# Rescheduling of the expert-rank matmul and its placement step within the software-pipelined attention and routing loop

A Trainium2 kernel in raw Bass, reviewed for correctness before it was run.

## The reference

~~~python
import numpy as np
import jax
import jax.numpy as jnp
def _softmax(x, axis=-1):
    return jax.nn.softmax(x, axis=axis)
def _gelu(x):
    return jax.nn.gelu(x, approximate=True)
def _silu(x):
    return jax.nn.silu(x)
def _sigmoid(x):
    return jax.nn.sigmoid(x)
def _layernorm(x, axis=-1, eps=1e-05):
    m = jnp.mean(x, axis=axis, keepdims=True)
    v = jnp.var(x, axis=axis, keepdims=True)
    return (x - m) / jnp.sqrt(v + eps)
def _scatter_add(tgt, idx, src, axis=0):
    return tgt.at[idx].add(src)
def _segment_sum(src, seg, n):
    return jax.ops.segment_sum(src, seg, n)
kernel_name = 'mk_xattn_ffn_d1_seqx_r4_dd53a2'
def setup_inputs(seed: int=0):
    np.random.seed(seed)
    _w = jnp.asarray
    def _rec_inputs():
        import jax
        import jax.numpy as jnp
        _rk = jax.random.key(seed)
        x = -0.0005207 + 1.001 * jax.random.normal(jax.random.fold_in(_rk, 1), (16, 100, 256), jnp.float32)
        _lenS = 100 - jax.random.randint(jax.random.fold_in(_rk, 7), (16,), 0, max(1, 100 // 4) + 1, jnp.int32)
        _lenS2 = 361 - jax.random.randint(jax.random.fold_in(_rk, 8), (16,), 0, max(1, 361 // 4) + 1, jnp.int32)
        _ctx_1024P = jax.random.normal(jax.random.fold_in(_rk, 11), (16, 16, 256), jnp.float32)
        _ctx_1024c = jax.random.dirichlet(jax.random.fold_in(_rk, 511), 0.3 * jnp.ones((16,), jnp.float32), (16, 361))
        _ctx_1024t = jnp.einsum('bsk,bkd->bsd', _ctx_1024c, _ctx_1024P)
        _ctx_1024t = _ctx_1024t * jax.lax.rsqrt(jnp.mean(jnp.square(_ctx_1024t)) + 1e-12) * 0.953939
        ctx_1024 = -0.000514642 + 1.00011 * (_ctx_1024t + 0.3 * jax.random.normal(jax.random.fold_in(_rk, 611), (16, 361, 256), jnp.float32))
        return (x, ctx_1024)
    x, ctx_1024 = _rec_inputs()
    def _L0_xattn_setup():
        import jax, jax.numpy as jnp
        import numpy as np
        EMBED_DIM = 256
        NUM_HEADS = 16
        HEAD_DIM = EMBED_DIM // NUM_HEADS
        WINDOW = 64
        def apply_rope(x):
            B, H, S, d = x.shape
            half = d // 2
            pos = jnp.arange(S, dtype=x.dtype)
            freqs = 1.0 / 10000.0 ** (jnp.arange(half, dtype=x.dtype) / half)
            ang = pos[:, None] * freqs[None, :]
            cos, sin = (jnp.cos(ang), jnp.sin(ang))
            x1, x2 = (x[..., :half], x[..., half:])
            return jnp.concatenate([x1 * cos - x2 * sin, x1 * sin + x2 * cos], axis=-1)
        def _forward(query, key, value, q_w, q_b, k_w, k_b, v_w, v_b, o_w, o_b):
            B, S_q, D = query.shape
            S_k = key.shape[1]
            H, d, W = (NUM_HEADS, HEAD_DIM, WINDOW)
            q = (query @ q_w.T + q_b).reshape(B, S_q, H, d).transpose(0, 2, 1, 3)
            k = (key @ k_w.T + k_b).reshape(B, S_k, H, d).transpose(0, 2, 1, 3)
            v = (value @ v_w.T + v_b).reshape(B, S_k, H, d).transpose(0, 2, 1, 3)
            q = apply_rope(q) * d ** (-0.5)
            k = apply_rope(k)
            q_pos = jnp.arange(S_q)[:, None]
            offsets = jnp.arange(-W, 1)[None, :]
            idx = q_pos + offsets
            local_mask = (idx < 0) | (idx >= S_k)
            gidx = jnp.clip(idx, 0, S_k - 1)
            k_win = k[:, :, gidx, :]
            v_win = v[:, :, gidx, :]
            scores = jnp.einsum('bhqd,bhqwd->bhqw', q, k_win)
            mask = local_mask[None, None, :, :]
            scores = jnp.where(mask, -jnp.inf, scores)
            m = jnp.max(scores, axis=-1, keepdims=True)
            m = jnp.where(jnp.isfinite(m), m, 0.0)
            e = jnp.exp(scores - m)
            denom = jnp.sum(e, axis=-1, keepdims=True)
            probs = jnp.where(denom > 0, e / jnp.where(denom > 0, denom, 1.0), 0.0)
            ctx = jnp.einsum('bhqw,bhqwd->bhqd', probs, v_win)
            ctx = ctx.transpose(0, 2, 1, 3).reshape(B, S_q, D)
            return ctx @ o_w.T + o_b
        key = jax.random.key(seed)
        ks = jax.random.split(key, 12)
        B, S, D = (1, 512, EMBED_DIM)
        scale = 1.0 / np.sqrt(D)
        inp = {'query': jax.random.normal(ks[0], (B, S, D), jnp.float32), 'key': jax.random.normal(ks[1], (B, S, D), jnp.float32), 'value': jax.random.normal(ks[2], (B, S, D), jnp.float32), 'q_w': jax.random.normal(ks[3], (D, D), jnp.float32) * scale, 'q_b': jax.random.normal(ks[4], (D,), jnp.float32) * 0.01, 'k_w': jax.random.normal(ks[5], (D, D), jnp.float32) * scale, 'k_b': jax.random.normal(ks[6], (D,), jnp.float32) * 0.01, 'v_w': jax.random.normal(ks[7], (D, D), jnp.float32) * scale, 'v_b': jax.random.normal(ks[8], (D,), jnp.float32) * 0.01, 'o_w': jax.random.normal(ks[9], (D, D), jnp.float32) * scale, 'o_b': jax.random.normal(ks[10], (D,), jnp.float32) * 0.01}
        return inp
    _L0_xattn_all = _L0_xattn_setup()
    _L0_xattn_in = {k: v for k, v in _L0_xattn_all.items() if k in ('q_w', 'q_b', 'k_w', 'k_b', 'v_w', 'v_b', 'o_w', 'o_b')}
    del _L0_xattn_all
    def _L0_ffn_setup():
        import jax, jax.numpy as jnp
        import numpy as np
        TOP_K = 2
        key = jax.random.key(seed)
        ks = jax.random.split(key, 5)
        B, S, H, I, E = (4, 512, 256, 1024, 8)
        scale_hi = (2.0 / (H + I)) ** 0.5
        scale_he = (2.0 / (H + E)) ** 0.5
        return {'x': jax.random.normal(ks[0], (B, S, H), dtype=jnp.float32), 'router_w': jax.random.normal(ks[1], (E, H), dtype=jnp.float32) * scale_he, 'gate_w': jax.random.normal(ks[2], (E, I, H), dtype=jnp.float32) * scale_hi, 'up_w': jax.random.normal(ks[3], (E, I, H), dtype=jnp.float32) * scale_hi, 'down_w': jax.random.normal(ks[4], (E, H, I), dtype=jnp.float32) * scale_hi}
    _L0_ffn_all = _L0_ffn_setup()
    _L0_ffn_in = {k: v for k, v in _L0_ffn_all.items() if k in ('router_w', 'gate_w', 'up_w', 'down_w')}
    del _L0_ffn_all
    return {'x': x, 'ctx_1024': ctx_1024, 'L0_xattn_q_w': _L0_xattn_in['q_w'], 'L0_xattn_q_b': _L0_xattn_in['q_b'], 'L0_xattn_k_w': _L0_xattn_in['k_w'], 'L0_xattn_k_b': _L0_xattn_in['k_b'], 'L0_xattn_v_w': _L0_xattn_in['v_w'], 'L0_xattn_v_b': _L0_xattn_in['v_b'], 'L0_xattn_o_w': _L0_xattn_in['o_w'], 'L0_xattn_o_b': _L0_xattn_in['o_b'], 'L0_ffn_router_w': _L0_ffn_in['router_w'], 'L0_ffn_gate_w': _L0_ffn_in['gate_w'], 'L0_ffn_up_w': _L0_ffn_in['up_w'], 'L0_ffn_down_w': _L0_ffn_in['down_w']}
def reference(x, ctx_1024, L0_xattn_q_w, L0_xattn_q_b, L0_xattn_k_w, L0_xattn_k_b, L0_xattn_v_w, L0_xattn_v_b, L0_xattn_o_w, L0_xattn_o_b, L0_ffn_router_w, L0_ffn_gate_w, L0_ffn_up_w, L0_ffn_down_w):
    import jax
    import jax.numpy as jnp
    def _L0_xattn_ref(query, key, value, q_w, q_b, k_w, k_b, v_w, v_b, o_w, o_b):
        import jax, jax.numpy as jnp
        import numpy as np
        EMBED_DIM = 256
        NUM_HEADS = 16
        HEAD_DIM = EMBED_DIM // NUM_HEADS
        WINDOW = 64
        def apply_rope(x):
            B, H, S, d = x.shape
            half = d // 2
            pos = jnp.arange(S, dtype=x.dtype)
            freqs = 1.0 / 10000.0 ** (jnp.arange(half, dtype=x.dtype) / half)
            ang = pos[:, None] * freqs[None, :]
            cos, sin = (jnp.cos(ang), jnp.sin(ang))
            x1, x2 = (x[..., :half], x[..., half:])
            return jnp.concatenate([x1 * cos - x2 * sin, x1 * sin + x2 * cos], axis=-1)
        def _forward(query, key, value, q_w, q_b, k_w, k_b, v_w, v_b, o_w, o_b):
            B, S_q, D = query.shape
            S_k = key.shape[1]
            H, d, W = (NUM_HEADS, HEAD_DIM, WINDOW)
            q = (query @ q_w.T + q_b).reshape(B, S_q, H, d).transpose(0, 2, 1, 3)
            k = (key @ k_w.T + k_b).reshape(B, S_k, H, d).transpose(0, 2, 1, 3)
            v = (value @ v_w.T + v_b).reshape(B, S_k, H, d).transpose(0, 2, 1, 3)
            q = apply_rope(q) * d ** (-0.5)
            k = apply_rope(k)
            q_pos = jnp.arange(S_q)[:, None]
            offsets = jnp.arange(-W, 1)[None, :]
            idx = q_pos + offsets
            local_mask = (idx < 0) | (idx >= S_k)
            gidx = jnp.clip(idx, 0, S_k - 1)
            k_win = k[:, :, gidx, :]
            v_win = v[:, :, gidx, :]
            scores = jnp.einsum('bhqd,bhqwd->bhqw', q, k_win)
            mask = local_mask[None, None, :, :]
            scores = jnp.where(mask, -jnp.inf, scores)
            m = jnp.max(scores, axis=-1, keepdims=True)
            m = jnp.where(jnp.isfinite(m), m, 0.0)
            e = jnp.exp(scores - m)
            denom = jnp.sum(e, axis=-1, keepdims=True)
            probs = jnp.where(denom > 0, e / jnp.where(denom > 0, denom, 1.0), 0.0)
            ctx = jnp.einsum('bhqw,bhqwd->bhqd', probs, v_win)
            ctx = ctx.transpose(0, 2, 1, 3).reshape(B, S_q, D)
            return ctx @ o_w.T + o_b
        return _forward(query, key, value, q_w, q_b, k_w, k_b, v_w, v_b, o_w, o_b)
    def _L0_ffn_ref(x, router_w, gate_w, up_w, down_w):
        import jax, jax.numpy as jnp
        import numpy as np
        TOP_K = 2
        B, S, H = x.shape
        E = router_w.shape[0]
        xf = x.reshape(-1, H)
        logits = xf @ router_w.T
        probs = jax.nn.softmax(logits, axis=-1)
        topk_p, topk_i = jax.lax.top_k(probs, TOP_K)
        topk_p = topk_p / topk_p.sum(axis=-1, keepdims=True)
        def body(out, inputs):
            e, gw, uw, dw = inputs
            sel = topk_i == e
            mask = sel.any(axis=-1)
            w_tok = (topk_p * sel).sum(axis=-1)
            cnt = mask.sum().astype(xf.dtype)
            mean_w = jnp.where(cnt > 0, w_tok.sum() / jnp.maximum(cnt, 1.0), 0.0)
            h = jax.nn.silu(xf @ gw.T) * (xf @ uw.T)
            eo = h @ dw.T
            out = out + mask[:, None].astype(xf.dtype) * eo * mean_w
            return (out, None)
        out0 = jnp.zeros_like(xf)
        out, _ = jax.lax.scan(body, out0, (jnp.arange(E), gate_w, up_w, down_w))
        return out.reshape(B, S, H)
    x = x + _L0_xattn_ref(_layernorm(x, axis=-1), ctx_1024, ctx_1024, L0_xattn_q_w, L0_xattn_q_b, L0_xattn_k_w, L0_xattn_k_b, L0_xattn_v_w, L0_xattn_v_b, L0_xattn_o_w, L0_xattn_o_b)
    x = x + _L0_ffn_ref(_layernorm(x, axis=-1), L0_ffn_router_w, L0_ffn_gate_w, L0_ffn_up_w, L0_ffn_down_w)
    return x
_drawn_inputs = setup_inputs
def setup_inputs(seed=0):
    import zlib
    import numpy as np
    out = dict(_drawn_inputs(seed))
    spreads = {}
    factors = {'L0_xattn_q_b': 8.0, 'L0_xattn_k_b': 22.411, 'L0_xattn_v_b': 2.942, 'L0_xattn_o_b': 4.195}
    for name, (base, spread) in spreads.items():
        noise = np.random.default_rng([zlib.crc32(name.encode()), seed]).standard_normal(out[name].shape)
        drawn = base * np.exp(spread * noise) if base else spread * noise
        out[name] = jnp.asarray(drawn.astype(out[name].dtype))
    for name, factor in factors.items():
        out[name] = (out[name] * factor).astype(out[name].dtype)
    return out
~~~

## The kernel before

This version passed the check below.

Parts that the change does not touch are left out, as marked.

~~~python
from contextlib import ExitStack
import numpy as np
import concourse.bass as bass
from concourse import mybir
F32 = mybir.dt.float32
F32R = mybir.dt.float32r
BF16 = mybir.dt.bfloat16
I32 = mybir.dt.int32
U32 = mybir.dt.uint32
ALU = mybir.AluOpType
ACT = mybir.ActivationFunctionType
AX = mybir.AxisListType
B, S, D = 16, 100, 256
H, DH, WINDOW = 16, 16, 64
E, FF, TOPK = 8, 1024, 2
EPS = 1e-5
TOK = B * S
P = 128
DC = D // P
HC = H // DC
FC = FF // P
NPAIR = B // 2
PT = 2 * S
QH = 4
NQ = 2 * H // QH
TILE = 128
MAXT = -(-TOK // TILE)
REGION = MAXT * TILE + TILE
RW = D + 1
MAXTILES = TOPK * TOK // TILE + E
NEG = -1e30
HF = FC // 2
HALF = FF // 2
THIRDS = 3
WT = DC * FF
WC = 512
CH = WT // WC
WCH = THIRDS * CH
WE = THIRDS * WT
FIELD = 6
assert MAXTILES < 1 << FIELD
C_ID, C_TRI, C_ONE, C_MASK = 0, 128, 256, 384
C_ROPE = C_MASK + S
C_PAR = C_ROPE + 4 * S
C_EXP = C_PAR + 2
C_BASE = C_EXP + E
C_TAIL = C_BASE + E
C_THR = C_TAIL + E
C_LT = C_THR + E * (MAXT - 1)
C_ALL = C_LT + (E + 1) * E
def shape_constants():
# ... lines 52 to 71 left out
    c[:, C_THR:C_LT] = np.tile(TILE * np.arange(1, MAXT), E)
# ... lines 73 to 77 left out
def build(nc, x, ctxT, wT, bT, brow, rwT, ffw, consts, rownum, out):
    ctx = ExitStack()
    with ctx:
        def sb(name, shape, dt=F32):
            return ctx.enter_context(nc.sbuf_tensor(name, shape, dt))
        def bank(name):
            return ctx.enter_context(nc.psum_tensor(name, [P, 512], F32))
        def sem(name):
            return ctx.enter_context(nc.semaphore(name))
        att_ctx = ctx.enter_context(ExitStack())
        def att_sb(name, shape, dt=F32):
            return att_ctx.enter_context(nc.sbuf_tensor(name, shape, dt))
        slots = nc.dram_tensor("slots", (E * REGION, RW), F32, kind="Internal").ap()
# ... lines 91 to 344 left out
        def _(pe):
            def quad(n):
                return n // (H // QH), n % (H // QH)
            def scores(i, n):
                N = NQ * i + n
# ... lines 350 to 367 left out
                    pe.wait_ge(s_pTc, N)
                for h in range(QH):
                    m = pe.transpose(b_pt[0:S, h * S:(h + 1) * S], probs[:, N % 3, h, :], ident[0:S, 0:S])
                m.then_inc(s_pT, 1)
            def values(N):
                i, n = divmod(N, NQ)
                b, s = quad(n)
                c = s * QH // HC
                pe.wait_ge(s_pTc, N + 1)
                if n == 0:
                    pe.wait_ge(s_vc, i + 1)
                if s == 0 and 2 * i + b:
                    pe.wait_ge(s_att, 2 * i + b)
                for g in range(QH // 2):
                    j = (s * QH % HC) // 2 + g
                    m = pe.matmul(b_pv[32 * j:32 * j + 32, c * PT:(c + 1) * PT],
                                  v_sb[:, i % 2, b, c * P + 32 * j:c * P + 32 * j + 32],
                                  probsT[:, N % 3, 2 * g:2 * g + 2, :],
                                  start=True, stop=True)
                m.then_inc(s_pv, 1)
            def xn_transpose(i):
                pe.wait_ge(s_xn, i + 1)
                small_free()
                for b in range(2):
                    for c in range(DC):
                        m = pe.transpose(b_small[:, (2 * c + b) * S:(2 * c + b + 1) * S],
                                         xn[:, b, c * P:(c + 1) * P], ident[0:S, 0:S])
                m.then_inc(s_xnT, 1)
                small_use(s_xnTc, i + 1)
            last_small = []
            def small_free():
                if last_small:
                    pe.wait_ge(*last_small[0])
            def small_use(s, v):
                last_small[:] = [(s, v)]
            def project(i, w, rhs, done):
                for c in range(DC):
                    for k in range(DC):
                        m = pe.matmul(b_proj[:, c * PT:(c + 1) * PT], w[:, k, c * P:(c + 1) * P], rhs(k),
                                      start=(k == 0), stop=(k == DC - 1))
                m.then_inc(done, 1)
            def k_project(i):
                if i == 0:
                    pe.wait_ge(s_wk, 32)
                pe.wait_ge(s_ctx[min(i, 2)], 16)
                if i >= 1:
                    pe.wait_ge(s_vc, i)
                project(i, wk, lambda k: ctx_all[:, k, tokens(i)], s_k)
            def q_project(i):
                if i == 0:
                    pe.wait_ge(s_w, 16 * 5)
                pe.wait_ge(s_xnTc, i + 1)
                pe.wait_ge(s_kc, i + 1)
                project(i, wq, lambda k: xnT[:, k, :], s_q)
            def v_project(i):
                pe.wait_ge(s_qc, i + 1)
                for b in range(2):
                    for k in range(DC):
                        t = i * PT + b * S
                        m = pe.matmul(b_proj[0:S, b * D:(b + 1) * D], ctx_all[:, k, t:t + S], wv[:, k, :],
                                      start=(k == 0), stop=(k == DC - 1))
                m.then_inc(s_v, 1)
            def den_transpose(r):
                pe.wait_ge(s_rx, r + 1)
                small_free()
                for c in range(DC):
                    m = pe.transpose(b_small[:, c * S:(c + 1) * S],
                                     rdenx[:, c * HC:(c + 1) * HC, :].rearrange("p h d -> p (h d)"),
                                     ident[0:S, 0:S])
                m.then_inc(s_rT, 1)
                small_use(s_rTc, r + 1)
            def o_project(r):
                i, b = divmod(r, 2)
                pe.wait_ge(s_att, r + 1)
                if b == 0 and i:
                    pe.wait_ge(s_x2, i)
                for k in range(DC):
                    m = pe.matmul(b_o[0:S, b * D:(b + 1) * D], att[:, b, k, :], wo[:, k, :],
                                  start=(k == 0), stop=(k == DC - 1))
                m.then_inc(s_o, 1)
            def x2_transpose(i):
                pe.wait_ge(s_xr, i + 1)
                small_free()
                for b in range(2):
                    for c in range(DC):
                        m = pe.transpose(b_small[:, (2 * b + c) * S:(2 * b + c + 1) * S],
                                         xrow[:, i % 2, b, c * P:(c + 1) * P], ident[0:S, 0:S])
                m.then_inc(s_x2T, 1)
                small_use(s_x2Tc, i + 1)
            def route_logits(i):
                pe.wait_ge(s_x2Tc, i + 1)
                small_free()
                for b in range(2):
                    for c in range(DC):
                        m = pe.matmul(b_small[0:S, b * E:(b + 1) * E], xn2T[:, b, c, :], rw_sb[:, c, :],
                                      start=(c == 0), stop=(c == DC - 1))
                m.then_inc(s_lg, 1)
                small_use(s_lgc, i + 1)
            def ranks(i):
                pe.wait_ge(s_ch, i + 1)
                small_free()
                o = b_small[0:S, 0:2 * E]
                pe.matmul(o, tri_bf[0:S, 0:S], chosen[:, :, :].rearrange("p b e -> p (b e)"),
                          start=True, stop=False)
                pe.matmul(o, ones_bf[0:S, 0:S], before[:, 0:2, :].rearrange("p b e -> p (b e)"),
                          start=False, stop=True).then_inc(s_rk, 1)
                small_use(s_rkc, i + 1)
            pe.wait_ge(s_cst, 16)
            pe.wait_ge(s_setup, 4)
            for i in range(-1, NPAIR + 2):
                cur, nxt, prv, old = 0 <= i < NPAIR, i + 1 < NPAIR, 0 <= i - 1 < NPAIR, 0 <= i - 2
                for n in range(NQ):
                    N = NQ * i + n
                    for m in ((N - 4,) if n % 4 == 0 else (N - 3,) if n % 4 == 2 else ()):
                        if 0 <= m < NQ * NPAIR:
                            values(m)
                    if cur:
                        scores(i, n)
                    if n == 2 and prv:
                        den_transpose(2 * i - 1)
                    if n == 5 and old:
                        ranks(i - 2)
                    if 0 <= N - 2 < NQ * NPAIR:
                        probs_transpose(N - 2)
                    if n == 0 and prv:
                        o_project(2 * i - 2)
                    if n == 0 and old:
                        x2_transpose(i - 2)
                    if n == (0 if i < 0 else 1) and nxt:
                        k_project(i + 1)
                    if n == 1 and nxt:
                        xn_transpose(i + 1)
                    if n == 3 and nxt:
                        q_project(i + 1)
                    if n == 3 and prv:
                        o_project(2 * i - 1)
                    if n == 5 and nxt:
                        v_project(i + 1)
                    if n == 6 and cur:
                        den_transpose(2 * i)
                    if n % 4 in (0, 1) and 0 <= N - 3 < NQ * NPAIR:
                        values(N - 3)
                    if n == 2 and old:
                        route_logits(i - 2)
            pe.wait_ge(s_ch, NPAIR)
            small_free()
            pe.matmul(b_small[:, 0:E], ones_bf[0:S, :], before[:, 2, :],
                      start=True, stop=True).then_inc(s_cnt, 1)
            pe.wait_ge(s_wacc, 1)
            pe.matmul(b_o[:, 0:E], cst[0:S, C_ONE:C_ONE + P], wacc[:, :],
                      start=True, stop=True).then_inc(s_wsum, 1)
            def tile_transpose(t):
                pe.wait_ge(s_in, 16 * (t + 1))
                for c in range(DC):
                    m = pe.transpose(b_xt[:, c * TILE:(c + 1) * TILE], xin[:, c * P:(c + 1) * P], ident)
                m.then_inc(s_xt, 1)
            def three_products(o, pairs_of_parts):
                n = len(pairs_of_parts)
                for k, (lh, ll, rh, rl) in enumerate(pairs_of_parts):
                    pe.matmul(o, lh, rh, start=(k == 0), stop=False)
                    pe.matmul(o, lh, rl, start=False, stop=False)
                    m = pe.matmul(o, ll, rh, start=False, stop=(k == n - 1))
                return m
            def hidden(par, half):
                for which, banks, done in ((0, b_gate, s_gate), (1, b_up, s_up)):
                    wh, wl = wpart(w_hi[par])[which], wpart(w_lo[par])[which]
                    cols = slice(half * HALF, (half + 1) * HALF)
                    three_products(banks[half][:, :], [(x_hi[:, c, :], x_lo[:, c, :], wh[:, c, cols], wl[:, c, cols])
                                                       for c in range(DC)]).then_inc(done, 1)
            def hidden_transpose(t, half):
                pe.wait_ge(s_h, 2 * t + half + 1)
                for f in range(HF):
                    m = pe.transpose(b_ht[half][:, f * TILE:(f + 1) * TILE],
                                     h_sb[:, half, f * P:(f + 1) * P], ident)
                m.then_inc(s_ht, 1)
            def project_down(par, t, half):
                pe.wait_ge(s_hlo, 2 * t + half + 1)
                wh, wl = wpart(w_hi[par])[2], wpart(w_lo[par])[2]
                for f in range(half * HF, (half + 1) * HF):
                    for k, (left, right) in enumerate(((h_hi, wh), (h_hi, wl), (h_lo, wh))):
                        m = pe.matmul(b_y[:, 0:D], left[:, f, :], right[:, f, :],
                                      start=(f == 0 and k == 0), stop=(f == FC - 1 and k == 2))
                m.then_inc(s_down, 1)
            def step(t, par, split_down, next_par, next_split, following):
                hidden_transpose(t, 0)
                hidden(par, 1)
                with ExitStack() as s:
                    if following is not None:
                        s.enter_context(pe.If(following))
                    tile_transpose(t + 1)
                pe.wait_ge(s_wlo, split_down)
                pe.wait_ge(s_y, t + 1)
                project_down(par, t, 0)
                hidden_transpose(t, 1)
                with ExitStack() as s:
                    if following is not None:
                        s.enter_context(pe.If(following))
                    pe.wait_ge(s_wlo, next_split)
                    pe.wait_ge(s_xlo, t + 2)
                    hidden(next_par, 0)
                project_down(par, t, 1)
            pe.wait_ge(s_first, 1)
            tile_transpose(0)
            pe.wait_ge(s_wlo, WCH)
            pe.wait_ge(s_xlo, 1)
            hidden(0, 0)
            with pe.Fori(0, E // 2) as ep:
                for par in range(2):
                    e = 2 * ep + par
                    lo, hi, end, _, following = tiles_of(pe, e)
                    split = pe.to_reg(WCH * (e + 1))
                    split_next = pe.to_reg(WCH * (e + 1) + 2 * CH)
                    with pe.If(end - lo), pe.Fori(lo, end) as t:
                        step(t, par, split, par, split, None)
                    step(end, par, split, 1 - par, split_next, following)
        @block.scalar
        def _(act_e):
            a = act_e
            a.dma_start(attw[:, 1], wT[:, 1]).then_inc(s_wk, 16)
            a.dma_start(attb[:, :, :], bT).then_inc(s_wk, 16)
            a.dma_start(attw[:, 0], wT[:, 0]).then_inc(s_w, 16)
            a.dma_start(biasrow[:, :, :], brow).then_inc(s_w, 16)
            a.dma_start(attw[:, 2:4], wT[:, 2:4]).then_inc(s_w, 16)
            a.dma_start(rw_sb[:, :, :], rwT).then_inc(s_w, 16)
            a.dma_start(rows_sb[:, :], rownum).then_inc(s_w, 16)
            def evac_proj(i, which, ready, done):
                a.wait_ge(ready, i + 1)
                if i >= 1:
                    a.wait_ge(s_krot if which else s_qrot, i)
                for c in range(DC):
                    m = nc.scalar.activation(proj[:, which, 2 * c:2 * c + 2, :],
                                             b_proj[:, c * PT:(c + 1) * PT].rearrange("p (b s) -> p b s", b=2),
                                             ACT.Identity, bias=attb[:, which, c:c + 1])
                m.then_inc(done, 1)
            def den_copy(r):
                a.wait_ge(s_rT, r + 1)
                if r >= 1:
                    a.wait_ge(s_att, r)
                nc.scalar.copy(rdenT[:, :, :].rearrange("p c s -> p (c s)"),
                               b_small[:, 0:DC * S]).then_inc(s_rTc, 1)
            a.wait_ge(s_wk, 32)
            for i in range(-1, NPAIR + 2):
                cur, nxt, prv = 0 <= i < NPAIR, i + 1 < NPAIR, 0 <= i - 1 < NPAIR
                for n in range(NQ):
                    N = NQ * i + n
                    if n == 2 and prv:
                        den_copy(2 * i - 1)
                    if 0 <= N - 2 < NQ * NPAIR:
                        M = N - 2
                        a.wait_ge(s_pT, M + 1)
                        if M >= 3:
                            a.wait_ge(s_pv, M - 2)
                        nc.scalar.copy(probsT[:, M % 3].rearrange("p h s -> p (h s)"),
                                       b_pt[0:S, 0:QH * S]).then_inc(s_pTc, 1)
                    if n == 6 and cur:
                        den_copy(2 * i)
                    if n == 1 and i == 1:
                        a.dma_start(w_raw[0][:, :], ffw[0]).then_inc(s_raw[0], 16)
                    if cur:
# ... lines 627 to 710 left out
        def _(v):
            V = nc.vector
# ... lines 713 to 751 left out
                link(V.tensor_tensor(sw, sw, bc(rope[:, 2 * which + 1:2 * which + 2, :], [P, 2 * DC, S]), ALU.mult))
                V.tensor_tensor(o, src, sw, ALU.add).then_inc(done, 1)
            def k_rotate(i):
                if i:
                    for q in s_kblk:
                        v.wait_ge(q, 16 * HC * i)
                rotate(i, 1, s_kc, krot[:, :, :], s_krot)
            def q_rotate(i):
                if i >= 2:
                    v.wait_ge(s_s, NQ * (i - 1))
                rotate(i, 0, s_qc, qrot[:, i % 2], s_qrot)
            def v_write(i):
                v.wait_ge(s_v, i + 1)
                if i >= 2:
                    v.wait_ge(s_pv, NQ * (i - 1))
                V.tensor_tensor(v_sb[:, i % 2], b_proj[0:S, 0:2 * D].rearrange("p (b d) -> p b d", b=2),
                                bc(biasrow[:, 0:1, :], [S, 2, D]), ALU.add).then_inc(s_vc, 1)
            def den(r):
                v.wait_ge(s_p, 4 * r + 4)
                link(V.reciprocal(rden[:, r % 2, :], psums[:, r % 2, :]))
                if r:
                    v.wait_ge(s_rT, r)
                V.tensor_copy(rdenx[:, :, :], bc(rden[:, r % 2, :].unsqueeze(2), [S, H, DH])).then_inc(s_rx, 1)
            def attend(r):
                b = r % 2
                v.wait_ge(s_pv, 4 * r + 4)
                v.wait_ge(s_rTc, r + 1)
                pv = b_pv[:, 0:DC * PT].rearrange("p (c h s) -> p c h s", c=DC, h=2)
                V.scalar_tensor_tensor(out=ev0[:, :, :], in0=pv[:, :, 0, :], scalar=cst[:, C_PAR:C_PAR + 1],
                                       in1=rdenT[:, :, :], op0=ALU.mult, op1=ALU.mult)
                link(V.scalar_tensor_tensor(out=ev1[:, :, :], in0=pv[:, :, 1, :],
                                            scalar=cst[:, C_PAR + 1:C_PAR + 2],
                                            in1=rdenT[:, :, :], op0=ALU.mult, op1=ALU.mult))
                if r >= 2:
                    v.wait_ge(s_o, r - 1)
                V.tensor_tensor(att[:, b], ev0[:, :, :], ev1[:, :, :], ALU.add).then_inc(s_att, 1)
            def residual(i):
                v.wait_ge(s_o, 2 * i + 2)
                xs = x_all[:, 2 * i:2 * i + 2, :]
                v.wait_ge(s_xob, i + 1)
                ins = V.tensor_tensor(xs, b_o[0:S, 0:2 * D].rearrange("p (b d) -> p b d", b=2), xs, ALU.add)
                ins.then_inc(s_x2, 1)
                v.wait_ge(s_x2, i + 1)
                norm_stats(xs, stats2, mv2, s_var2)
            def rows_write(i):
                v.wait_ge(s_rstd2, i + 1)
                if i >= 2:
                    v.wait_ge(s_scat[i % 2], 16 * TOPK * 2 * (i // 2))
                for b in range(2):
                    V.tensor_copy(xrow[:, i % 2, b, D:RW].bitcast(I32), rows_sb[0:S, 2 * i + b:2 * i + b + 1])
                    ins = V.tensor_scalar(xrow[:, i % 2, b, 0:D], x_all[:, 2 * i + b, :], mv2[:, b, 0:1],
                                          rstd2[:, b:b + 1], ALU.subtract, ALU.mult)
                ins.then_inc(s_xr, 1)
            def choose(i):
                v.wait_ge(s_lg, i + 1)
                V.tensor_copy(logits[:, :, :].rearrange("p b e -> p (b e)"), b_small[0:S, 0:2 * E]).then_inc(s_lgc, 1)
                v.wait_ge(s_lgc, i + 1)
                for b in range(2):
                    V.max(top[:, i, b, :], logits[:, b, :]).then_inc(dve, 1)
                    links[0] += 1
                v.wait_ge(dve, links[0])
                for b in range(2):
                    V.max_index(topi[:, b, :], top[:, i, b, :], logits[:, b, :]).then_inc(dve, 1)
                    links[0] += 1
            def choose_masks(i):
                v.wait_ge(dve, links[0])
                link(V.tensor_copy(choice[:, :, :].rearrange("p k b -> p b k"), topi[:, :, 0:TOPK]))
                m = sel[:, i]
                V.tensor_copy(before[:, 0, :], before[:, 2, :])
                link(V.tensor_tensor(m, bc(cst[0:S, C_EXP:C_EXP + E].unsqueeze(1), [S, 4, E]),
                                     bc(choice[:, :, :].rearrange("p k b -> p (k b)").unsqueeze(2), [S, 4, E]),
                                     ALU.is_equal))
            def choose_counts(i):
                m = sel[:, i]
                link(V.tensor_tensor(chosen[:, :, :], m[:, 0:2, :], m[:, 2:4, :], ALU.add))
                link(V.tensor_tensor(before[:, 1, :], before[:, 0, :], chosen[:, 0, :], ALU.add))
                V.tensor_tensor(before[:, 2, :], before[:, 1, :], chosen[:, 1, :], ALU.add).then_inc(s_ch, 1)
            def places(i):
                v.wait_ge(s_rk, i + 1)
                V.tensor_tensor(place[:, :, :], b_small[0:S, 0:2 * E].rearrange("p (b e) -> p b e", b=2),
                                bc(cst[0:S, C_BASE:C_BASE + E].unsqueeze(1), [S, 2, E]), ALU.add
                                ).then_inc(s_rkc, 1)
                v.wait_ge(s_rkc, i + 1)
                m = sel[:, i]
                for k in range(TOPK):
                    ins = V.tensor_tensor(placed[:, 2 * k:2 * k + 2, :], m[:, 2 * k:2 * k + 2, :], place[:, :, :], ALU.mult)
                link(ins)
                link(V.tensor_reduce(dest[:, :], placed[:, :, :], AX.X, ALU.add))
                if i >= 2:
                    v.wait_ge(s_scat[i % 2], 16 * TOPK * 2 * (i // 2))
                V.tensor_copy(desti[:, i % 2, :], dest[:, :]).then_inc(s_dest, 1)
            for n, free in enumerate((s_xt, s_id, s_down, s_idnow, s_scaled, s_scaled)):
                V.memset(credit[:, n:n + 1], 0.0).then_inc(free, 1)
            xn_stats(0)
            for i in range(-1, NPAIR + 2):
                cur, nxt, prv, old = 0 <= i < NPAIR, i + 1 < NPAIR, 0 <= i - 1 < NPAIR, 0 <= i - 2
                for n in range(NQ):
                    N = NQ * i + n
                    if cur:
                        v.wait_ge(s_s, N + 1)
                        if N >= 4:
                            v.wait_ge(s_p, N - 3)
                        V.tensor_reduce(negmax[:, N % 4, :],
                                        b_s[N % 3][0:S, 0:QH * S].rearrange("p (h s) -> p h s", h=QH),
                                        AX.X, ALU.max, negate=True).then_inc(s_max, 1)
                    if n == 0 and nxt:
                        xn_write(i + 1)
                    if n == 1 and prv:
                        den(2 * i - 1)
                    if n == 2 and prv:
                        attend(2 * i - 1)
                    if n == (0 if i < 0 else 2) and nxt:
                        k_rotate(i + 1)
                    if n == 3 and old:
                        choose(i - 2)
                        choose_masks(i - 2)
                    if n == 4 and old:
                        choose_counts(i - 2)
                    if n == 4 and nxt:
                        q_rotate(i + 1)
                    if n == 5 and old:
                        places(i - 2)
                    if n == 5 and cur:
                        den(2 * i)
                    if n == 5 and prv:
                        residual(i - 1)
                    if n == 6 and cur:
                        attend(2 * i)
                    if n == 6 and prv:
                        rows_write(i - 1)
                    if n == 7 and nxt:
                        if i < 0:
                            v.wait_ge(s_w, 16 * 5)
                        v_write(i + 1)
                    if n == 7 and i + 2 < NPAIR:
                        xn_stats(i + 2)
            V.tensor_tensor(delta[:, :, :].rearrange("p k t -> p t k"),
                            top[:, :, :, 0:TOPK].rearrange("p i b k -> p (i b) k"),
                            bc(top[:, :, :, 0:1].rearrange("p i b k -> p (i b) k"), [S, B, TOPK]),
                            ALU.subtract).then_inc(s_dl, 1)
            v.wait_ge(s_cnt, 1)
            link(V.tensor_copy(cnt[:, :], b_small[:, 0:E]))
            V.tensor_tensor(taili[:, :], cnt[:, :], cst[:, C_TAIL:C_TAIL + E], ALU.add).then_inc(s_tail, 1)
            link(V.tensor_tensor(over[:, :, :], bc(cnt[0:1, :].unsqueeze(2), [1, E, MAXT - 1]),
                                 cst[0:1, C_THR:C_LT].rearrange("p (e j) -> p e j", e=E), ALU.is_gt))
            link(V.tensor_reduce(ntile[:, :], over[:, :, :], AX.X, ALU.add))
            link(V.tensor_scalar(ntile1[:, :], ntile[:, :], 1.0, None, ALU.add))
            link(V.tensor_tensor(upto[:, :, :], bc(ntile1[:, :].unsqueeze(1), [1, E + 1, E]),
                                 cst[0:1, C_LT:C_ALL].rearrange("p (j e) -> p j e", e=E), ALU.mult))
            link(V.tensor_reduce(first_f[:, :], upto[:, :, :], AX.X, ALU.add))
            V.tensor_copy(first[:, :], first_f[:, :])
            V.tensor_scalar(more[:, :], cst[0:1, C_EXP:C_EXP + E], float(E - 1), None, ALU.is_lt)
            link(V.tensor_scalar(nsplit[:, :], ntile1[:, :], float(THIRDS), None, ALU.min))
            V.scalar_tensor_tensor(out=plan_a[:, :], in0=first_f[:, 1:E + 1], scalar=float(1 << FIELD),
                                   in1=first_f[:, 0:E], op0=ALU.mult, op1=ALU.add)
            link(V.tensor_tensor(mid[:, :], first_f[:, 0:E], nsplit[:, :], ALU.add))
            link(V.scalar_tensor_tensor(out=plan_b[:, :], in0=mid[:, :], scalar=float(1 << 2 * FIELD),
                                        in1=plan_a[:, :], op0=ALU.mult, op1=ALU.add))
            V.scalar_tensor_tensor(out=plan[:, :], in0=more[:, :], scalar=float(1 << 3 * FIELD),
                                   in1=plan_b[:, :], op0=ALU.mult, op1=ALU.add).then_inc(s_first, 1)
            link(V.tensor_scalar(cnt1[:, :], cnt[:, :], 1.0, None, ALU.max))
            link(V.reciprocal(crec[:, :], cnt1[:, :]))
            v.wait_ge(s_et, 1)
            link(V.tensor_tensor(esum[:, :], etop[:, 0, :], etop[:, 1, :], ALU.add))
            link(V.reciprocal(erec[:, :], esum[:, :]))
            link(V.tensor_tensor(wtop[:, :, :], etop[:, :, :], bc(erec[:, :].unsqueeze(1), [S, TOPK, B]), ALU.mult))
            for k in range(TOPK):
                ins = V.tensor_tensor(wsel[:, :, 2 * k:2 * k + 2, :], sel[:, :, 2 * k:2 * k + 2, :],
                                      bc(wtop[:, k, :].rearrange("p (i b) -> p i b", b=2).unsqueeze(3),
                                         [S, NPAIR, 2, E]), ALU.mult)
            link(ins)
            V.tensor_reduce(wacc[:, :], wsel[:, :, :, :].rearrange("p i k e -> p e (i k)"), AX.X,
                            ALU.add).then_inc(s_wacc, 1)
            v.wait_ge(s_wsum, 1)
            V.tensor_tensor(meanw[:, :], b_o[:, 0:E], crec[:, :], ALU.mult).then_inc(s_mean, 1)
            v.wait_ge(s_first, 1)
            def x_low(t):
                v.wait_ge(s_xhi, t + 1)
                V.tensor_tensor(x_lo[:, :, :].rearrange("p c t -> p (c t)"), b_xt[:, 0:DC * TILE],
                                x_hi[:, :, :].rearrange("p c t -> p (c t)"), ALU.subtract).then_inc(s_xlo, 1)
            def take_ids(t, column):
                v.wait_ge(s_in, 16 * (t + 1))
                V.tensor_copy(idnext[:, column], xin[:, D:RW].bitcast(I32)).then_inc(s_id, 1)
            def gated(t, half):
                v.wait_ge(s_up, 2 * t + half + 1)
                v.wait_ge(s_act, 2 * t + half + 1)
                V.tensor_tensor(h_sb[:, half, :], b_up[half][:, :], act[:, half, :], ALU.mult).then_inc(s_h, 1)
            def hidden_low(t, half):
                v.wait_ge(s_hhi, 2 * t + half + 1)
                rows = slice(half * HF, (half + 1) * HF)
                V.tensor_tensor(h_lo[:, rows, :].rearrange("p f t -> p (f t)"), b_ht[half][:, :],
                                h_hi[:, rows, :].rearrange("p f t -> p (f t)"), ALU.subtract).then_inc(s_hlo, 1)
            def take_output(t):
                v.wait_ge(s_down, 2 * t + 1)
                v.wait_ge(s_scaled, t + 1)
                V.tensor_copy(y_raw[:, :], b_y[:, 0:D]).then_inc(s_y, 1)
            def weights_low(e, par, third, chunk):
                col = third * WT + chunk * WC
                v.wait_ge(s_whi, WCH * e + CH * third + (chunk + 1))
                V.tensor_tensor(w_lo[1 - par][:, bass.ds(col, WC)], w_raw[par][:, bass.ds(col, WC)],
                                w_hi[1 - par][:, bass.ds(col, WC)], ALU.subtract).then_inc(s_wlo, 1)
            def step(e, t, third, par, final=False):
                hidden_low(t, 0)
                take_output(t)
                for n, work in enumerate((lambda: gated(t, 1), lambda: final or x_low(t + 1),
                                          lambda: hidden_low(t, 1), lambda: final or gated(t + 1, 0))):
                    if third is not None:
                        weights_low(e, par, third, n)
                    work()
                    if n == 2 and not final:
                        v.wait_ge(s_idnow, t + 1)
                        take_ids(t + 1, bass.ds((t + 1) & 1, 1))
            def expert(e, par, split):
                lo, hi, end, m, _ = tiles_of(v, e)
                if not split:
                    with v.If(end - lo), v.Fori(lo, end) as t:
                        step(e, t, None, par)
                    step(e, end, None, par, final=True)
                    take_output(hi)
                    return
                left = v.snap((THIRDS - (m - lo)) & 3)
                with v.If(left), v.Fori(0, left) as third:
                    for n in range(CH):
                        weights_low(e, par, third, n)
                with v.Fori(lo, m) as t:
                    step(e, t, nc.s_assert_within((t - lo + left) & 3, 0, THIRDS - 1), par)
                with v.If(hi - m), v.Fori(m, hi) as t:
                    step(e, t, None, par)
            x_low(0)
            take_ids(0, slice(0, 1))
            gated(0, 0)
            with v.Fori(0, E // 2 - 1) as ep:
                for par in range(2):
                    expert(2 * ep + par, par, True)
            expert(E - 2, 0, True)
            expert(E - 1, 1, False)
        @block.gpsimd
        def _(g):
            G = nc.gpsimd
            G.memset(tailrow[:, :], 0.0).then_inc(s_zero, 1)
            G.memset(eps_exp[:, :], -0.5).then_inc(s_zero, 1)
            G.memset(kblk[:, :, :, :, :].rearrange("p a c h t -> p (a c h t)"), 0.0).then_inc(s_zero, 1)
            ps = [0]
            def inverse_deviation(i, var, m, v_e, o, done, used):
                g.wait_ge(var, i + 1)
                if i:
                    g.wait_ge(used, i)
                G.tensor_scalar(v_e[:, :], m[:, :, 1], EPS, None, ALU.add).then_inc(pool_self, 1)
                ps[0] += 1
                g.wait_ge(pool_self, ps[0])
                G.tensor_tensor(o[:, :], v_e[:, :], eps_exp[0:S, :], ALU.pow).then_inc(done, 1)
# ... lines 1003 to 1068 left out
def kernel(**inputs):
# ... lines 1070 to 1088 left out
    args = [nc.dram_tensor(f"in_{k}", a.shape, mybir.dt.from_np(a.dtype), kind="ExternalInput").ap()
            for k, a in host.items()]
    out = nc.dram_tensor("out_0", (TOK + P, D), F32, kind="ExternalOutput").ap()
# ... lines 1092 to 1095 left out
~~~

## The change

The attention loop overlaps one pair's scores with the output projection and routing of earlier pairs. The change moves the rank matmuls of pair `i - 2` on the tensor engine, and the placement arithmetic on the vector engine that consumes them, from slot 5 to slot 6. This gives `choose_counts` more time to finish before `ranks` needs it. It also lets `den`, `residual`, `attend` and `rows_write` run ahead of the placement work on the vector engine.

~~~diff
--- before.py
+++ after.py
@@ -484,10 +484,8 @@
                     if cur:
                         scores(i, n)
                     if n == 2 and prv:
                         den_transpose(2 * i - 1)
-                    if n == 5 and old:
-                        ranks(i - 2)
                     if 0 <= N - 2 < NQ * NPAIR:
                         probs_transpose(N - 2)
                     if n == 0 and prv:
                         o_project(2 * i - 2)
@@ -502,8 +500,10 @@
                     if n == 3 and prv:
                         o_project(2 * i - 1)
                     if n == 5 and nxt:
                         v_project(i + 1)
+                    if n == 6 and old:
+                        ranks(i - 2)
                     if n == 6 and cur:
                         den_transpose(2 * i)
                     if n % 4 in (0, 1) and 0 <= N - 3 < NQ * NPAIR:
                         values(N - 3)
@@ -868,18 +868,18 @@
                     if n == 4 and old:
                         choose_counts(i - 2)
                     if n == 4 and nxt:
                         q_rotate(i + 1)
-                    if n == 5 and old:
-                        places(i - 2)
                     if n == 5 and cur:
                         den(2 * i)
                     if n == 5 and prv:
                         residual(i - 1)
                     if n == 6 and cur:
                         attend(2 * i)
                     if n == 6 and prv:
                         rows_write(i - 1)
+                    if n == 6 and old:
+                        places(i - 2)
                     if n == 7 and nxt:
                         if i < 0:
                             v.wait_ge(s_w, 16 * 5)
                         v_write(i + 1)
~~~

## The check

The check is the build for the chip, then a run in the instruction-level simulator with its race detector on. The run must end, and the outputs must be finite and agree with the reference within bounds. The ways it can end:

A. it passes
B. a data race: two accesses to the same memory (SBUF, PSUM or DRAM) that nothing orders, a PSUM bank conflict among them
C. a semaphore race: a wait that different increments can meet, or an increment or clear that is not ordered with a wait and can change what the wait sees
D. deadlock or hang: instructions wait on each other for ever, whether the build finds the cycle, the simulator stops, or the run times out
E. NaN or inf turns up in an output or on the way
F. wrong values: finite, but they differ from the reference by more than the check allows
G. a read of memory that was never written or still holds another tile's data, or an access out of bounds
H. the build refuses the kernel: no space, an operand or instruction that the hardware rules do not allow, or a check of the builder such as low-precision accumulation
I. the chip stops the program with an error

## The review, before the run

The change alters only program order on two engines, so the main risk is a new wait cycle. The shared resource is the PSUM bank `b_small`. The tensor engine guards it with `last_small`: each user in the attention loop first waits for the previous user's consumer (`small_free`), then records its own consumer (`small_use`).

**Users of `b_small` in trip i, tensor engine order.** With `cur` and `old` both true (i = 2..7) the order is:
- `x2_transpose(i-2)` at n=0
- `xn_transpose(i+1)` at n=1, when `nxt`
- `den_transpose(2i-1)` and then `route_logits(i-2)` at n=2
- `ranks(i-2)` and then `den_transpose(2i)` at n=6

So `den_transpose(2i)` still follows `ranks(i-2)` directly. Its `small_free()` waits for `s_rkc >= i-1`, recorded by `small_use(s_rkc, i + 1)` inside `ranks`.

**Who raises `s_rkc`.** The increment is in `places`, on the vector add that reads `b_small[0:S, 0:2 * E]`. The `credit` memsets pre-increment `s_xt`, `s_id`, `s_down`, `s_idnow` and `s_scaled`, not `s_rkc`.

**Where `places(i-2)` now stands.** At n=6 the vector engine runs `attend(2 * i)`, `rows_write(i - 1)`, then `places(i - 2)`. `attend(r)` begins with `v.wait_ge(s_pv, 4 * r + 4)` and `v.wait_ge(s_rTc, r + 1)`. `s_rTc` comes from `den_copy(r)` on the scalar engine, which starts with `a.wait_ge(s_rT, r + 1)`. `s_rT` comes from `den_transpose(r)`.

**Numbers at i = 2, n = 6 (N = 22), the first trip with `old`.**
- Tensor engine: `values(19)`, `scores(2, 6)` and `probs_transpose(20)` go through. `ranks(0)` has `s_ch >= 1` from `choose_counts(0)` at n=4 and `s_lgc >= 1` from `choose(0)` at n=3, so it issues and `s_rk` becomes 1. `den_transpose(4)` has `s_rx >= 5` from `den(4)` at n=5, then waits for `s_rkc >= 1`, which is 0.
- Scalar engine: `den_copy(4)` waits for `s_rT >= 5`. `den_transpose(0..3)` have run, so it is 4.
- Vector engine: `attend(4)` passes `s_pv >= 20` and waits for `s_rTc >= 5`, which is 4. `places(0)`, the only source of `s_rkc`, is behind it in the same in-order stream.

The loop is tensor → vector → scalar → tensor, and no outside increment can break it. In the old order `places` stood at n=5 ahead of `den(2i)` and `attend(2i)`, so `s_rkc` rose without needing `den_transpose(2i)`. At i = 8 and 9 `cur` is false and the cycle is absent, but the run stops at i = 2.

**Checked and safe.**
- Trips i = -1, 0 and 1 are unchanged, because `old` is false.
- `chosen` and `before` are rewritten one trip later, after `places` has waited on `s_rk` on the same engine. Reading them at n=6 adds no hazard.
- `sel[:, i]` is indexed per pair, so a later `places` reads the right masks.
- `desti[:, i % 2]` keeps its `s_scat` wait, and `s_dest` keeps its count.
- `residual(1)` at n=5 waits for `s_o >= 4`, met by `o_project(3)` at n=3, which itself needs `attend(3)` at n=2. The vector engine therefore reaches n=6.
- Shapes, dtypes, PSUM start/stop flags and numerics are untouched. No instruction is new, so the build has nothing new to refuse.
- `b_small` stays serialized by `last_small`, so there is no bank conflict or overwrite before the block.

The least trusted place is the vector engine's n=6 sequence, `attend(2 * i)` ahead of `places(i - 2)`, against `ranks` ahead of `den_transpose(2 * i)` on the tensor engine. The two engines take the two jobs in opposite order over a single bank.

Chances: A 2%, B 1%, C 1%, D 95%, E 0%, F 0%, G 0%, H 1%, I 0%.

Forecast: D.

## The result

The version deadlocked.

~~~text
DeadlockException: Deadlock detected!
simulate(): machine quiescent with 17 timeline(s) still parked — deadlock:
  core 0 I-137: parked on SemWait { wait: SyncWait { sync_type: semaphore, id: 124, ant_name: Some("s_krot"), wait_mode: sem_ge_imm, wait_value: Some(5), wait_reg: None }, receive_overhead_ns: 0 }
  core 0 I-2540: parked on SemWait { wait: SyncWait { sync_type: semaphore, id: 135, ant_name: Some("s_rT"), wait_mode: sem_ge_imm, wait_value: Some(5), wait_reg: None }, receive_overhead_ns: 4 }
  core 0 I-4020: parked on SemWait { wait: SyncWait { sync_type: semaphore, id: 136, ant_name: Some("s_rTc"), wait_mode: sem_ge_imm, wait_value: Some(5), wait_reg: None }, receive_overhead_ns: 7 }
  core 0 I-4021: parked on DeviceAcquire { device: Engine { engine: DVE, component: WAIT_STAGE }, role: OTHER, parts: DeviceParts { mask: 65535, mode: 0 } }
  core 0 I-4023: parked on DeviceAcquire { device: Engine { engine: DVE, component: WAIT_STAGE }, role: OTHER, parts: DeviceParts { mask: 65535, mode: 0 } }
  core 0 I-5734: parked on SemWait { wait: SyncWait { sync_type: semaphore, id: 154, ant_name: Some("s_dest"), wait_mode: sem_ge_imm, wait_value: Some(1), wait_reg: None }, receive_overhead_ns: 8 }
  core 0 I-989: parked on DeviceAcquire { device: Engine { engine: PE, component: WAIT_STAGE }, role: OTHER, parts: DeviceParts { mask: 65535, mode: 0 } }
  core 0 I-989: parked on SemWait { wait: SyncWait { sync_type: semaphore, id: 153, ant_name: Some("s_rkc"), wait_mode: sem_ge_imm, wait_value: Some(1), wait_reg: None }, receive_overhead_ns: 29 }
  core 0 I-990: parked on DeviceAcquire { device: Engine { engine: PE, component: WAIT_STAGE }, role: OTHER, parts: DeviceParts { mask: 65535, mode: 0 } }
  core 0 I-992: parked on DeviceAcquire { device: Engine { engine: PE, component: WAIT_STAGE }, role: OTHER, parts: DeviceParts { mask: 65535, mode: 0 } }
  core 0 I-993: parked on DeviceAcquire { device: Engine { engine: PE, component: WAIT_STAGE }, role: OTHER, parts: DeviceParts { mask: 65535, mode: 0 } }
  core 0 I-995: parked on DeviceAcquire { device: Engine { engine: PE, component: WAIT_STAGE }, role: OTHER, parts: DeviceParts { mask: 65535, mode: 0 } }
  Core 0: ACT waits for PE, PE waits for DVE, DVE waits for ACT.
  The program has branches, so an instruction said to be still to come may never run.
  Core 0: ACT is stuck at I-2540 (EventSemaphore, just before kernel.py:606): s_rT (Sem135) is 4 and must be >= 5. PE I-990 (Matmult, kernel.py:434) would add 1, but comes 1 instruction after I-989, where PE is stuck; 11 more instructions would add to it.
[cut]
~~~

## The repair

A later version passed the same check. Against the failing version:

~~~diff
--- before.py
+++ after.py
@@ -495,22 +495,22 @@
                         k_project(i + 1)
                     if n == 1 and nxt:
                         xn_transpose(i + 1)
                     if n == 3 and nxt:
                         q_project(i + 1)
                     if n == 3 and prv:
                         o_project(2 * i - 1)
                     if n == 5 and nxt:
                         v_project(i + 1)
+                    if n == 6 and cur:
+                        den_transpose(2 * i)
                     if n == 6 and old:
                         ranks(i - 2)
-                    if n == 6 and cur:
-                        den_transpose(2 * i)
                     if n % 4 in (0, 1) and 0 <= N - 3 < NQ * NPAIR:
                         values(N - 3)
                     if n == 2 and old:
                         route_logits(i - 2)
             pe.wait_ge(s_ch, NPAIR)
             small_free()
             pe.matmul(b_small[:, 0:E], ones_bf[0:S, :], before[:, 2, :],
                       start=True, stop=True).then_inc(s_cnt, 1)
             pe.wait_ge(s_wacc, 1)
~~~

## Why

The fault is a mismatch of order between two in-order instruction streams that share the bank `b_small`.

**Tensor engine, n = 6, after the change.** `ranks(i - 2)` comes first and `den_transpose(2 * i)` second. `ranks` ends with `small_use(s_rkc, i + 1)`. The `small_free()` inside `den_transpose` therefore waits for `s_rkc`, the signal that `places` has read the bank.

**Vector engine, n = 6.** `attend(2 * i)` comes first, then `rows_write(i - 1)`, then `places(i - 2)`. `attend` contains `v.wait_ge(s_rTc, r + 1)`. `places` holds the only increment of `s_rkc` shown.

**Scalar engine, n = 6.** `den_copy(2 * i)` raises `s_rTc`, but starts with `a.wait_ge(s_rT, r + 1)`. `den_transpose` raises `s_rT`.

The first trip with both `cur` and `old` is i = 2.
- The earlier transposes are `den_transpose(0)` in trip 0, 1 and 2 in trip 1, and 3 at n = 2 of trip 2, so `s_rT` is 4.
- At n = 6 the tensor engine issues `values(19)`, `scores(2, 6)`, `probs_transpose(20)` and `ranks(0)`. It then stops in `den_transpose(4)` on `s_rkc >= 1`.
- The scalar engine stops in `den_copy(4)` on `s_rT >= 5`.
- The vector engine stops in `attend(4)` on `s_rTc >= 5`, since `s_pv >= 20` was met by `values(19)`. `places(0)` stands behind it in code order.

The message matches each item. The tensor engine is parked at `s_rkc` with wait value 1, the scalar engine at `s_rT` (4, must be >= 5), and I-4020 at `s_rTc` with wait value 5. The tool says "11 more instructions would add to it": of 16 transposes four have run and one is next, which leaves 11. The parked waits on `s_krot` (5) and `s_dest` (1) are victims. The fifth `s_krot` increment comes from `k_rotate(4)` in trip 3, and the first `s_dest` increment from `places(0)`.

Before the change, `places` ran at n = 5, ahead of `attend(2 * i)`, so `s_rkc` did not depend on `den_transpose(2 * i)`. The relocation of `ranks` on the tensor engine kept it ahead of `den_transpose`. The relocation of `places` on the vector engine took it past `attend`. The second of these reversed the relative order.

**The repair** swaps the two `if n == 6` blocks on the tensor engine and nothing else.
- In trip 2, `den_transpose(4)` now finds `s_lgc` as the last recorded consumer. `choose(0)` raised that at n = 3.
- The transpose issues, `den_copy(4)` raises `s_rTc` to 5, and `attend(4)` passes.
- `ranks(0)` then waits for `s_rTc >= 5` before it writes the bank, so the transpose is not overwritten before it is copied.
- `places(0)` follows on the vector engine and raises `s_rkc`. The next user, `x2_transpose(1)` in trip 3, waits for that.

This removes the cycle rather than hiding it: every use of the bank still waits for the previous reader. `places` stays at n = 6 in the repaired version, so its new slot alone is not a fault.

Moving `places(i - 2)` ahead of `attend(2 * i)` on the vector engine should also break the cycle (not run). What the move gains in time is not shown.

## On a chip

It would hang on a chip too: three in-order engine streams each wait for a semaphore increment that lies behind another stream's wait. This rests on the code, and on the Trainium skill's page "Debugging Trainium Hangs", which lists an unsatisfiable set of semaphore waits among the causes of a kernel hang; no chip run is shown.

## The review in hindsight

The review was right, in letter and in mechanism. The deciding step was to follow the bank's guard past the moved block to its next user: "`den_transpose(2i)` still follows `ranks(i-2)` directly", so its `small_free()` waits for `s_rkc`. It then located the only source of `s_rkc`, `places`, behind `attend` on the vector engine.

The numbers at i = 2, n = 6 agree with the tool on all three engines: `s_rkc >= 1`, `s_rT` at 4 against 5, and `s_rTc >= 5`. It also cleared several other waits ahead of the stop: `s_pv >= 20`, `s_ch`, `s_lgc`, `s_rx` and `residual(1)`. That supports the claim that the engines reach the cycle, and the parked waits in the message confirm it.

Its closing remark, that the two engines "take the two jobs in opposite order over a single bank", is what the repair undoes.

## What to carry to other kernels

When a producer and its consumer are moved together to another slot, compare their new neighbours on every engine: where jobs take turns in one buffer, the reader that frees it must not stand behind a wait for the next job's result, even one that comes through another engine. A guard that waits for "the previous user's consumer" makes a dependency out of mere program order, so find which user now precedes which and who raises that signal. Then take the first trip in which both jobs run and write down each engine's first unmet wait; if the increments lie behind one another in a ring, the kernel stops there.
